# A change to a kernel

A Trainium2 kernel in raw Bass. Each change is traced through the code before it is run; then its result is given, and at the end why.

## The inputs

From the reference program:

~~~python
kernel_name = 'mk_decoder_postln_d1_seqx_r4_e0d5b6'
~~~

The reference program's inputs, by name, type and shape:

~~~text
x: float32 [2, 1024, 256]
ctx_1024: float32 [2, 77, 256]
mask_BxSxS2_ik1: int32 [2, 1024, 77]
L0_attn_Wq: float32 [256, 256]
L0_attn_Wk: float32 [256, 256]
L0_attn_Wv: float32 [256, 256]
L0_xattn_Wq: float32 [256, 256]
L0_xattn_bq: float32 [256]
L0_xattn_Wk: float32 [256, 256]
L0_xattn_bk: float32 [256]
L0_xattn_Wv: float32 [256, 256]
L0_xattn_bv: float32 [256]
L0_xattn_Wo: float32 [256, 256]
L0_xattn_bo: float32 [256]
L0_ffn_Wg: float32 [256, 8]
L0_ffn_bg: float32 [8]
L0_ffn_W1: float32 [8, 256, 512]
L0_ffn_b1: float32 [8, 512]
L0_ffn_W2: float32 [8, 512, 256]
L0_ffn_b2: float32 [8, 256]
L0_ffn_gamma: float32 [256]
L0_ffn_beta: float32 [256]
~~~

## The kernel

This version passes the check below. Parts that the changes do not touch are left out, as marked.

~~~python
from contextlib import ExitStack
import concourse.bass as bass
from concourse import mybir
ALU = mybir.AluOpType
ACT = mybir.ActivationFunctionType
AX_X = mybir.AxisListType.X
F32 = mybir.dt.float32
BF16 = mybir.dt.bfloat16
I32 = mybir.dt.int32
U32 = mybir.dt.uint32
P = 128
B, S, D = 2, 1024, 256
H, HD = 16, 16
SC = 77
NE, F = 8, 512
NT = B * S // P
C2 = D // P
TG = B * S // 512
# ... lines 19 to 25 left out
PR = 8
EPS = 1e-5
INV4 = 0.25
MASKED = -4.0e9
# ... lines 30 to 35 stand in the diff
VROWS = [min(P, HALF * SC - c * P) for c in range(VC)]
V_HEADS = [(c * P // SC, (c * P + VROWS[c] - 1) // SC + 1) for c in range(VC)]
OW = HD + 1
TURNS = [[(h, c) for c in range(VC - 1)] for h in range(2)] + [[(h, VC - 1) for h in range(2)]]
V_RUNS = []
for _h in range(HALF):
# ... lines 42 to 47 left out
MAXROW = 96
KROWS = 98
# ... lines 50 to 59 left out
HT = NT // 2
HB = (2 * S + NE * (P - 1)) // P
XROWS = HB * P
FILLS = 4
# ... lines 64 to 67 left out
FREE = 320
def build(nc, t):
    with ExitStack() as ctx:
        def sb(name, shape, dt=F32):
            return ctx.enter_context(nc.sbuf_tensor(name, shape, dt))
        def sem(name):
            return ctx.enter_context(nc.semaphore(name))
        bank = [ctx.enter_context(nc.psum_tensor(f"bank{i}", [P, 512], F32)) for i in range(4, 8)]
        quad = ctx.enter_context(nc.psum_tensor("quad", [P, 4, 512], F32))
        bank = [quad[:, i, :] for i in range(4)] + [b[:, :] for b in bank]
        scratch = {w: nc.dram_tensor(f"{w}_parts", (2 * B, 3, HD, 2 * GH * S), BF16, kind="Internal").ap()
# ... lines 79 to 83 left out
        ident = sb("ident", [P, P])
# ... lines 85 to 88 left out
        before = sb("before", [P, P])
# ... lines 90 to 105 left out
        ctxT = context.enter_context(nc.sbuf_tensor("ctxT", [P, C2, B * SC], F32))
# ... lines 107 to 145 left out
        def sb1(name, shape, dt=F32):
            return first.enter_context(nc.sbuf_tensor(name, shape, dt))
# ... lines 148 to 163 left out
        def sbe(name, shape, dt=F32):
            return early.enter_context(nc.sbuf_tensor(name, shape, dt))
# ... lines 166 to 176 left out
        def sb2(name, shape, dt=F32):
            return second.enter_context(nc.sbuf_tensor(name, shape, dt))
        x1T = sb2("x1T", [P, C2, 512])
        q2T = sb2("q2T", [P, 2, 512])
        sc2 = sb2("sc2", [P, SR, H, SC])
        max2 = sb2("max2", [P, SR, H])
# ... lines 183 to 189 stand in the diff
        xb = xb32[:, :, :].bitcast(BF16)
        xtag = xb32[:, :, D:XW]
        xbT = sb("xbT", [P, 3, 4, P], BF16)
        hid = sb("hid", [P, 2, FC, P])
# ... lines 194 to 197 left out
        yg = sb("yg", [P, HT, 2, D])
        loaded = {n: sem(n) for n in ("const_loaded", "soon_loaded", "late_loaded")}
        w_loaded = [sem(f"w_loaded{i}") for i in range(3)]
        xT_loaded = [sem(f"xT_loaded{i}") for i in range(TG)]
# ... lines 202 to 218 left out
        q2_ready, q2_done = sem("q2_ready"), sem("q2_done")
        s2_ready, s2_taken, s2_max, s2_shifted, p2_exp = map(sem, ("s2_ready", "s2_taken", "s2_max", "s2_shifted", "p2_exp"))
        p2_turned, pT_done = map(sem, ("p2_turned", "pT_done"))
        o2_ready, o2_recip, o2_scaled, o2_turned, o2T_done = map(sem, ("o2_ready", "o2_recip", "o2_scaled", "o2_turned", "o2T_done"))
        y2_ready, y2_done = sem("y2_ready"), sem("y2_done")
        x2_done, x2_turned, x2T_done, xrow_done, xlow_done = map(sem, ("x2_done", "x2_turned", "x2T_done", "xrow_done", "xlow_done"))
        logits_ready, gap_done, gap_exp, stat_done, mom_done = map(sem, ("logits_ready", "gap_done", "gap_exp", "stat_done", "mom_done"))
        pool_chain, xb_done = sem("pool_chain"), sem("xb_done")
        last_done = sem("last_done")
        logits_taken, constants_set, constants_done = sem("logits_taken"), sem("constants_set"), sem("constants_done")
# ... lines 229 to 240 left out
        yg_loaded = [sem(f"yg_loaded{i}") for i in range(HT // 2)]
        dest_done = sem("dest_done")
        mixed, normed = sem("mixed"), sem("normed")
        tile_loaded = [sem(f"tile_loaded{n}") for n in range(HT)]
        y_weighted, first_scaled, first_done = map(sem, ("y_weighted", "first_scaled", "first_done"))
        block = ctx.enter_context(nc.Block())
# ... lines 247 to 258 stand in the diff
        SPREAD1 = [5 + j // 2 if j < HT else 1 + j for j in range(2 * HT)]
        JOBS = [(g, w, half) for b in range(B) for half in range(2) for g in (2 * b, 2 * b + 1) for w in (0, 1)]
        QK_JOBS, V_JOBS, EARLY_JOBS = 4 * TG, 2 * TG, 8
        QK_BANK = [(4, 5, 0, 1)[n % 4] if n < EARLY_JOBS else 7 for n in range(QK_JOBS)]
# ... lines 263 to 265 left out
        V_BANK = [6 + m % 2 for m in range(V_JOBS)]
# ... lines 267 to 278 left out
        def _(sp):
# ... lines 280 to 283 left out
            for g in range(2):
                load_input(g)
                if g == 0:
                    for i, n in enumerate(("wk", "wv")):
                        sp.dma_start(w_in[n][:, :, :], t[n + "T"].rearrange("(c p) n -> p c n", p=P)).then_inc(w_loaded[i + 1], 16)
                    sp.dma_start(ident[:, :], t["ident"]).then_inc(loaded["const_loaded"], 16)
            def load_late():
# ... lines 291 to 295 left out
                with nc.allow_non_contiguous_dma(reason="the small bias of the experts goes over the partitions"):
                    for dst, src in late:
                        sp.dma_start(dst, src).then_inc(loaded["late_loaded"], 16)
            def store_parts(n):
# ... lines 300 to 302 left out
                for part in range(3):
                    if part == 0:
                        sp.wait_ge(hi_done, n + 1)
                    elif part == 1:
# ... lines 307 to 312 left out
                    dst = scratch[name][b * 2 + half, kept, :, :].rearrange(layout, h=2, s=512)[g % 2]
                    sp.dma_start(dst, parts[:, n % RING, part, :]).then_inc(parts_stored[n % RING], 16)
            def load_group(pair, slot):
                for i in range(RING):
                    sp.wait_ge(parts_stored[i], 48 * (pair + 1))
                for row, part, n in Q_BLOCKS:
                    src = scratch["q"][pair:pair + 1, part:part + n, :, :].rearrange("o r d (h g s) -> g (o r d) h s", h=2, g=2)[slot]
                    sp.dma_start(qstack[slot][row:row + n * HD, :, :, :].rearrange("p h j s -> p h (j s)"), src).then_inc(stack_loaded[slot], 16)
                for row, part, n in K_BLOCKS if pair + slot else ():
                    src = scratch["k"][pair:pair + 1, part:part + n, :, :].rearrange("o r d (g s) -> g (o r d) s", g=2)[slot]
                    sp.dma_start(kstack[slot][row:row + n * HD, :, :].rearrange("p j s -> p (j s)"), src).then_inc(stack_loaded[slot], 16)
# ... lines 324 to 341 left out
            for h, s0, n, c, row in V_RUNS:
                sp.dma_start(vbd[row:row + n, :, :, c, h * OW:h * OW + HD].rearrange("p b h d -> p (b h) d"),
                             v2[s0:s0 + n, :, :].rearrange("p b (h d) -> p (b h) d", h=2)[:, :, h * HD:(h + 1) * HD]).then_inc(v2_placed, 16)
# ... lines 345 to 362 left out
            for dst, src in w_all:
                sp.dma_start(dst[:, :], src).then_inc(w_loaded_all, 16)
            def load_block(m):
                h, i = m // HB, m % HB
                if i == 0:
                    sp.wait_ge(scattered[h], 16 * 2 * HT)
# ... lines 369 to 381 left out
            sp.wait_ge(q2_ready, 2 * TG)
            for m in range(LEAD):
                load_block(m)
            sp.wait_ge(o2_scaled, NT)
# ... lines 386 to 401 left out
        def _(pe):
            def project(n, c):
# ... lines 404 to 410 left out
                mm = pe.matmul(bank[QK_BANK[n]], w_in[("wq", "wk")[w]][:, c, half * P:half * P + P], xT[:, c, g * 512:g * 512 + 512],
                               start=(c == 0), stop=(c == C2 - 1))
                if c == C2 - 1:
                    mm.then_inc(qk_ready, 1)
            def project_v(m, steps):
# ... lines 416 to 426 left out
                for step in steps:
                    i, c = step // C2, step % C2
                    tok = g * 512 + (2 * pair + i) * P
                    mm = pe.matmul(bank[V_BANK[m]][:, i * D:(i + 1) * D], xT[:, c, tok:tok + P], w_in["wv"][:, c, :],
                                   start=(c == 0), stop=(c == C2 - 1))
                if step == 3:
                    mm.then_inc(v_ready, 1)
            def project_k2(half):
# ... lines 435 to 437 left out
                for c in range(C2):
                    mm = pe.matmul(bank[6][:, half * B * SC:(half + 1) * B * SC], w_in["cwk"][:, c, half * P:half * P + P], ctxT[:, c, :],
                                   start=(c == 0), stop=(c == C2 - 1))
                if half:
                    mm.then_inc(cross_ready, 1)
            def project_v2(b):
                for c in range(C2):
                    mm = pe.matmul(bank[7][0:SC, b * D:(b + 1) * D], ctxT[:, c, b * SC:(b + 1) * SC], w_in["cwv"][:, c, :],
                                   start=(c == 0), stop=(c == C2 - 1))
                if b == B - 1:
                    mm.then_inc(cross_ready, 1)
            def max_pair(u, k, p, halves=(0, 1)):
# ... lines 450 to 453 left out
                for e in halves:
                    mm = pe.matmul(bank[2 * (p % 2) + e], q, kstack[slot][0:MAXROW, j, e * 512:e * 512 + 512],
                                   start=True, stop=True)
                if e == 1:
                    mm.then_inc(max_ready, 1)
# ... lines 459 to 467 left out
            def scores(u, k, i):
                slot, half, kt, j = unit_slot(k), k % 2, i // 4, i % 4
                pe.wait_ge(probs_ready, u * STEPS + i + 1)
                mm = pe.matmul(bank[4 + i % 2], kstack[slot][0:KROWS, j, kt * P:kt * P + P],
                               qstack[slot][0:KROWS, half, j, :], start=True, stop=True)
                mm.then_inc(scores_ready, 1)
                return mm
# ... lines 475 to 490 left out
            for p in range(16):
# ... lines 492 to 494 left out
                elif p in (3, 4):
# ... lines 496 to 507 left out
            def turn_x1(g):
                pe.wait_ge(x1_done, g * 4 + 4)
                if g == 0:
                    pe.wait_ge(loaded["late_loaded"], 16 * LATE)
                    pe.wait_ge(max_taken, UNITS * 16 + 2)
# ... lines 513 to 519 stand in the diff
                    tr.then_inc(x1_turned, 1)
            def project_q2(g, half):
                if half == 0:
                    pe.wait_ge(x1T_done, g * 2 + 2)
                for c in range(C2):
                    mm = pe.matmul(bank[Q2_BANK[g] + half], w_in["cwq"][:, c, half * P:half * P + P], x1T[:, c, :], start=(c == 0), stop=(c == C2 - 1))
                mm.then_inc(q2_ready, 1)
            def scores2(n, half):
                g, i = n // 4, n % 4
                if half == 0:
                    if i == 0:
# ... lines 531 to 538 stand in the diff
                                   kbd[rows_, g // 2, half, 2 * e:2 * e + 2, :].rearrange("p h s -> p (h s)"),
                                   start=True, stop=True, skip_group_check=True)
                if half == 1:
                    mm.then_inc(s2_ready, 1)
# ... lines 543 to 585 stand in the diff
                                       start=(c == 0), stop=(c == C2 - 1))
                    mm.then_inc(y2_ready, 1)
            def turn_x2(g):
                pe.wait_ge(x2_done, g * 4 + 4)
                pe.wait_ge(q2_done, min(2 * g + 6, 2 * TG))
                if g == TG - 2:
                    pe.wait_ge(s2_taken, NT)
                    pe.wait_ge(ranks_taken, 1)
                for c in range(C2):
                    for i in range(4):
                        tr = pe.transpose(bank[X2_BANK[g] + c][:, i * P:i * P + P], xres[:, 4 * g + i, c * P:c * P + P], ident[:, :])
                    tr.then_inc(x2_turned, 1)
            def turn_last(c):
                if c == 0:
                    pe.wait_ge(x2_done, NT)
                    pe.wait_ge(tab_done, 1)
                    pe.wait_ge(s2_taken, NT)
                else:
                    pe.wait_ge(x2T_done, 2 * TG - 1)
                for i in range(4):
                    tr = pe.transpose(bank[3][:, i * P:i * P + P], xres[:, NT - 4 + i, c * P:c * P + P], ident[:, :])
                tr.then_inc(x2_turned, 1)
            def logits2(g):
# ... lines 609 to 616 stand in the diff
                                       start=(c == 0), stop=(c == C2 - 1))
                mm.then_inc(logits_ready, 1)
            def rank(g):
                h = g // 2
                pe.wait_ge(chosen_done, g + 1)
                if h:
                    pe.wait_ge(logits_taken, TG)
                if g == 0:
                    pe.wait_ge(constants_done, 2)
                    pe.wait_ge(s2_taken, NT)
                for i in range(4):
                    n = 4 * (g % 2) + i
                    pe.matmul(RANKS[h][:, n, :], before16[:, :], chosen[:, 4 * g + i, :], start=(n == 0), stop=True, skip_group_check=True)
                    later = chosen[:, 4 * g + i:4 * g + i + 1, :].to_broadcast([P, HT - n, NE])
                    mm = pe.matmul(RANKS[h][:, n + 1:HT + 1, :], ones16[:, :], later, start=(n == 0), stop=True, skip_group_check=True)
                mm.then_inc(ranks_ready, 1)
# ... lines 633 to 638 left out
            def turn_out(u):
# ... lines 640 to 642 left out
                for qt in range(4):
                    tr = pe.transpose(bank[7][:, qt * P:qt * P + P], outT[:, qt * P:qt * P + P], ident[:, :])
                tr.then_inc(o_turned, 1)
            def unit(it, k, last):
                u = it * 4 + k
                def ahead(i):
                    if i < STEPS:
                        scores(u, k, i)
                    elif not (last and k == 3):
# ... lines 652 to 666 left out
                for m in range(KT):
# ... lines 668 to 685 left out
                    if last and k == 3:
                        if m == 0:
                            turn_x1(0)
                        elif m == 1:
                            for half in range(2):
                                project_q2(0, half)
                            pe.wait_ge(mask_step, MASK_STEPS)
                        elif m in START2:
                            for half in range(2):
                                scores2(START2.index(m), half)
# ... lines 696 to 706 left out
            for n in range(NT):
                g, i = n // 4, n % 4
                def next_scores(half):
# ... lines 710 to 745 stand in the diff
            def load_start(m):
                h, i = m // HB, m % HB
                if i == 0:
                    pe.wait_ge(start_done, h + 1)
                return pe.value_load(start_of[0:1, h, i:i + 1], min_val=0, max_val=(NE - 1) * P)
            def start_hidden(m):
                if m == 0:
                    pe.wait_ge(w_loaded_all, 16 * len(w_all))
                    pe.wait_ge(s2_taken, NT)
                pe.wait_ge(xbT_done, m + 1)
                if m < 3:
                    pe.wait_ge(logits_taken, max(m + 1, 2))
            def hidden(m, at, steps):
                terms = [(half, part, c) for c in range(C2) for half, part in ((0, 0), (0, 1), (1, 0))]
                for step in steps:
                    fc, k = step // len(terms), step % len(terms)
                    half, part, c = terms[k]
                    mm = pe.matmul(bank[m % 3][:, fc * P:(fc + 1) * P], w1[half][c][fc][:, bass.ds(at, P)],
                                   xbT[:, m % 3, 2 * part + c, :], start=(k == 0), stop=(k == len(terms) - 1))
                    if step == HSTEPS - 1:
                        mm.then_inc(h_ready, 1)
            def start_output(m):
# ... lines 768 to 770 left out
                else:
                    pe.wait_ge(y2_done, NT)
            def output(m, at, step):
                fc, a = step // 2, (hh, hl)[step % 2]
                n = 2 * D if a is hh else D
                mm = pe.matmul(bank[Y_BANK[m % 2]][:, 0:n], a[:, m % 2, fc, :], w2[fc][:, bass.ds(at * (2 * D // P), n)],
                               start=(step == 0), stop=(fc == FC - 1), skip_group_check=True)
                if step == YSTEPS - 1:
                    mm.then_inc(y_ready, 1)
# ... lines 780 to 785 left out
            project_o2(TG - 1)
# ... lines 787 to 811 left out
        def _(dve):
# ... lines 813 to 841 left out
            def negate(u, k):
                m, hi, low = rowmax[:, k % 2, :], negparts[:, k % 2, 0:16], negparts[:, k % 2, 16:32]
                dve.wait_ge(max_taken, u * 16 + 18)
                dve.tensor_scalar(hi, m, -1.0, None, ALU.mult).then_inc(neg_hi, 1)
                dve.wait_ge(neg_hi, u + 1)
                dve.scalar_tensor_tensor(low, m, -1.0, hi, ALU.mult, ALU.subtract).then_inc(neg_parts, 1)
# ... lines 848 to 881 left out
            def root_moments(lo, hi):
                row = [lnv[:, i, lo:hi] for i in range(8)]
                roots[0] += 1
                dve.wait_ge(root_done, roots[0])
                link(dve.tensor_tensor(row[T0], row[ROOT], row[ROOT], ALU.mult))
                link(dve.scalar_tensor_tensor(row[T0], row[T0], -0.5, row[VAR], ALU.mult, ALU.mult))
                link(dve.scalar_tensor_tensor(row[RSTD], row[T0], 1.5, row[ROOT], ALU.add, ALU.mult))
            def moments(lo, hi):
                start_moments(lo, hi)
                root_moments(lo, hi)
            def add_attention(tiles):
                marks = {}
                for n in list(tiles) + [None]:
# ... lines 895 to 906 left out
            def norm_x1(g):
                if g:
                    dve.wait_ge(x1_turned, g * 2)
                    dve.wait_ge(x1b_done, 4 * g)
                for i in range(4):
                    n = g * 4 + i
                    dve.tensor_scalar(x1[:, i, :], xres[:, n, :], lnv[:, MEAN, n:n + 1], lnv[:, RSTD, n:n + 1],
                                      ALU.subtract, ALU.mult).then_inc(x1_done, 1)
            def take(n):
# ... lines 916 to 918 left out
                dve.tensor_tensor(sc2[:, n % SR, :, :].rearrange("p (e h) s -> p e h s", e=4),
                                  quad[:, :, 0:4 * SC].rearrange("p e (h s) -> p e h s", s=SC),
                                  cap[:, n:n + 1, :].rearrange("p o (u s) -> p o u s", u=1).to_broadcast([P, 4, 4, SC]),
                                  ALU.min).then_inc(s2_taken, 1)
# ... lines 923 to 936 stand in the diff
            def last_shift():
                n = NT - 1
                dve.wait_ge(s2_max, n + 1)
                sc = sc2[:, n % SR, :, :]
                dve.tensor_tensor(sc, sc, over_heads(max2[:, n % SR, :]), ALU.subtract).then_inc(last_shifted, 1)
            def residual2(g):
                dve.wait_ge(x1b_done, 4 * g + 4)
                for i in range(5):
                    n = 4 * g + i
                    if i < 4:
                        dve.wait_ge(y2_ready, (n | 1) + 1)
                        dve.tensor_tensor(xres[:, n, :], bank[6 + i // 2][:, (i % 2) * D:(i % 2 + 1) * D], xres[:, n, :], ALU.add).then_inc(y2_done, 1)
                    if i:
                        dve.wait_ge(y2_done, n)
                        bn = dve.bn_stats(stats[:, n - 1, :], xres[:, n - 1, :])
                return bn
            def norm_x2(g):
                for n in range(4 * g, 4 * g + 4):
                    dve.tensor_scalar(xres[:, n, :], xres[:, n, :], lnv[:, MEAN, n:n + 1], lnv[:, RSTD, n:n + 1],
                                      ALU.subtract, ALU.mult).then_inc(x2_done, 1)
            def top_two(g):
                tiles = slice(4 * g, 4 * g + 4)
                dve.wait_ge(logits_ready, g + 1)
                dve.tensor_tensor(logits[:, tiles, :], LOGITS[g].rearrange("p (n e) -> p n e", e=NE),
                                  bg[:, :].rearrange("p (o e) -> p o e", o=1).to_broadcast([P, 4, NE]), ALU.add).then_inc(logits_taken, 1)
                dve.wait_ge(logits_taken, g + 1)
                for n in range(4 * g, 4 * g + 4):
                    mx = dve.max(top[:, n, :], logits[:, n, :])
                link(mx)
                for n in range(4 * g, 4 * g + 4):
                    mx = dve.max_index(topi[:, n, :], top[:, n, :], logits[:, n, :])
                link(mx)
                link(dve.tensor_copy(topf[:, tiles, :], topi[:, tiles, :]))
                for j in range(2):
                    pk = dve.tensor_tensor(pick[:, j, tiles, :], iota[:, 0:NE].rearrange("p (o e) -> p o e", o=1).to_broadcast([P, 4, NE]),
                                           topf[:, tiles, j:j + 1].to_broadcast([P, 4, NE]), ALU.is_equal)
                link(pk)
                dve.tensor_tensor(chosen[:, tiles, :], pick[:, 0, tiles, :], pick[:, 1, tiles, :], ALU.add).then_inc(chosen_done, 1)
                dve.tensor_copy(tag[:, tiles, 0], slots[:, tiles])
                dve.tensor_copy(tag[:, tiles, 1], topf[:, tiles, 0])
            def place(h):
                tiles = slice(HT * h, HT * h + HT)
                count, ends, starts = (blocks[:, i, :] for i in range(3))
                total = ranked[:, HT, :]
# ... lines 981 to 995 left out
                dve.tensor_copy(rowof[:, :, tiles], rowf[:, :, tiles]).then_inc(row_done, 1)
# ... lines 997 to 1001 left out
                dve.tensor_tensor(gw[:, tiles, 0], top[:, tiles, 1], top[:, tiles, 0], ALU.subtract).then_inc(gap_done, 1)
            def weigh(h):
                tiles = slice(HT * h, HT * h + HT)
# ... lines 1005 to 1030 left out
            def mix(g, j=None):
                h = g // 2
                tiles = range(4 * g, 4 * g + 4) if j is None else range(4 * g + 2 * j, 4 * g + 2 * j + 2)
                for n in tiles:
                    if h:
                        dve.wait_ge(tile_loaded[n % HT], 16)
# ... lines 1037 to 1044 left out
            def normalise(u):
                sums = bank[7].rearrange("p (q j c) -> p q j c", q=4, c=VW)
                dve.wait_ge(o_turned, u + 2)
                dve.reciprocal(rden[:, :].rearrange("p (q j) -> p q j", q=4), sums[:, :, :, HD]).then_inc(o_recip, 1)
                dve.wait_ge(o_recip, u + 1)
                inv = rden[:, :].rearrange("p (q j o) -> p q j o", q=4, o=1).to_broadcast([P, 4, GH, HD])
                dst = attn[:, u // 4, u % 4, :, :].rearrange("p q (j d) -> p q j d", d=HD)
                dve.tensor_tensor(dst, sums[:, :, :, 0:HD], inv, ALU.mult).then_inc(o_normed, 1)
            def unit(it, k, last):
# ... lines 1054 to 1067 left out
                elif not (last and k == 3):
                    for p in range(AHEAD):
# ... lines 1070 to 1072 left out
                        elif p == 2 and job is not None:
                            split_mid(job)
                        elif p == 3 and job is not None:
                            split_low(job)
                if last and k == 3:
# ... lines 1078 to 1083 left out
                    norm_x1(1)
                if last and k == 2:
# ... lines 1086 to 1090 left out
                    norm_x1(0)
# ... lines 1092 to 1095 left out
                unit(3, k, True)
            normalise(UNITS - 1)
            for n in range(NT):
                g, i = n // 4, n % 4
# ... lines 1100 to 1130 stand in the diff
            start_moments(NT - 4, NT)
            def group_stats(k, g):
                dve.wait_ge(mixed if k == 0 else normed, g + 1)
                for n in range(4 * g, 4 * g + 4):
                    dve.bn_stats(stats[:, n, :], acc[:, n, :]).then_inc(stat_done, 1)
                dve.wait_ge(stat_done, 4 * ORDER.index((k, g)) + 4)
                start_moments(4 * g, 4 * g + 4)
            def centre(g):
                root_moments(4 * g, 4 * g + 4)
# ... lines 1140 to 1142 left out
            def first_norm(g):
                dve.wait_ge(xb_done, g + 1)
                for n in range(4 * g, 4 * g + 4):
                    ins = dve.scalar_tensor_tensor(acc[:, n, :], acc[:, n, :], lnv[:, RSTD, n:n + 1], xbeta[n // HT][:, n % HT, :], ALU.mult, ALU.add)
                ins.then_inc(normed, 1)
            def last_moments(g):
                lo, hi = 4 * g, 4 * g + 4
                root_moments(lo, hi)
                dve.scalar_tensor_tensor(lnv[:, 6, lo:hi], lnv[:, MEAN, lo:hi], -1.0, lnv[:, RSTD, lo:hi], ALU.mult, ALU.mult).then_inc(mom_done, 1)
            def last_norm(g):
                root_moments(4 * g, 4 * g + 4)
# ... lines 1154 to 1156 left out
            for m in range(BLOCKS):
# ... lines 1158 to 1161 left out
                if m == 0:
                    root_moments(NT - 4, NT)
                    norm_x2(TG - 1)
                    weigh(0)
                elif m == 3:
                    top_two(TG - 1)
                elif m == 5:
                    place(1)
                elif m == 7:
                    weigh(1)
                for g in range(2):
                    if m == MIX[g]:
                        mix(g, 0)
                    elif m == MIX[g] + 1:
                        mix(g, 1)
                    elif m == MIX[g] + 2:
# ... lines 1178 to 1186 left out
            def mix_weighted(g):
                tiles, own = slice(4 * g, 4 * g + 4), slice(4 * (g % 2), 4 * (g % 2) + 4)
                dve.wait_ge(y_weighted, 8)
                link(dve.tensor_tensor(acc[:, tiles, :], yg[:, own, 0, :], yg[:, own, 1, :], ALU.add))
                dve.tensor_tensor(acc[:, tiles, :], acc[:, tiles, :], xres[:, tiles, :], ALU.add).then_inc(mixed, 1)
            def scale_first(g):
                lo, hi = 4 * g, 4 * g + 4
                root_moments(lo, hi)
                dve.scalar_tensor_tensor(lnv[:, 6, lo:hi], lnv[:, MEAN, lo:hi], -1.0, lnv[:, RSTD, lo:hi], ALU.mult, ALU.mult).then_inc(first_scaled, 1)
            def times_gamma(g):
                tiles = slice(4 * g, 4 * g + 4)
                dve.wait_ge(first_done, 4 * (g - 1))
                link(dve.tensor_tensor(acc[:, tiles, :], acc[:, tiles, :], rows["gamma"][:, :].rearrange("p (o d) -> p o d", o=1).to_broadcast([P, 4, D]), ALU.mult))
            def plus_beta(g):
                tiles, own = slice(4 * g, 4 * g + 4), slice(4 * (g % 2), 4 * (g % 2) + 4)
                dve.wait_ge(xb_done, g + 1)
                dve.tensor_tensor(acc[:, tiles, :], acc[:, tiles, :], xbeta[g // 2][:, own, :], ALU.add).then_inc(normed, 1)
# ... lines 1204 to 1219 left out
        def _(act):
            def high(n):
# ... lines 1222 to 1224 left out
                act.activation(parts[:, n % RING, 0, :], bank[QK_BANK[n]], ACT.Copy).then_inc(hi_done, 1)
# ... lines 1226 to 1242 left out
            with nc.allow_non_contiguous_dma(reason="small bias vectors go over the partitions"):
                for dst, src in soon:
                    act.dma_start(dst, src).then_inc(loaded["soon_loaded"], 16)
            act.wait_ge(v_zeroed, 2)
            act.activation(credit[:, 6:7], v_all[:, 0, 0, 0, HD:HD + 1], ACT.Exp)
            for n in range(4):
                high(n)
            for m in range(4):
                high(4 + m)
                keep_values(m)
                if m == 1:
                    for i in range(RING):
                        act.wait_ge(parts_stored[i], 48)
                    for row, part, n in K_BLOCKS:
                        src = scratch["k"][0:1, part:part + n, :, :].rearrange("o r d (g s) -> g (o r d) s", g=2)[0]
                        act.dma_start(kstack[0][row:row + n * HD, :, :].rearrange("p j s -> p (j s)"), src).then_inc(stack_loaded[0], 16)
# ... lines 1259 to 1275 left out
            def keep_turned(n):
                g, i = n // 4, n % 4
                at = slice(n % PT * P, n % PT * P + P)
                if n >= PT:
                    act.wait_ge(o2_ready, n - PT + 1)
                for j, chunks in enumerate(TURNS):
                    m = 3 * n + j
                    act.wait_ge(p2_turned, m + 1)
# ... lines 1284 to 1290 stand in the diff
                    if g:
                        act.wait_ge(q2_ready, g * 2)
                    act.activation(x1T[:, c, :], bank[X1_BANK[g] + c], ACT.Copy).then_inc(x1T_done, 1)
            def keep_q2(g):
                for half in range(2):
                    act.wait_ge(q2_ready, g * 2 + half + 1)
# ... lines 1297 to 1308 stand in the diff
                for c in range(C2):
                    act.wait_ge(x2_turned, 2 * g + c + 1)
                    act.activation(x2T[:, c, :], bank[X2_BANK[g] + c], ACT.Copy).then_inc(x2T_done, 1)
            def keep_high(g):
                for n in range(4 * g, 4 * g + 4):
                    act.activation(xrow[:, n, 0:D], xres[:, n, :], ACT.Copy).then_inc(xrow_done, 1)
            def keep_last(c):
                if c == 0:
                    act.wait_ge(logits_ready, TG - 1)
                act.wait_ge(x2_turned, 2 * (TG - 1) + c + 1)
                act.activation(x2T[:, c, :], bank[3], ACT.Copy).then_inc(x2T_done, 1)
                if c == 1:
                    keep_high(TG - 1)
            def unit(it, k, last):
                u = it * 4 + k
                for i in range(2, STEPS):
# ... lines 1325 to 1327 left out
                    if last and k == 3:
                        if i == 5:
                            keep_x1T(0)
                        elif i == 9:
                            keep_q2(0)
                        elif i == 4 * START2[1] + 5:
                            exp2(0)
                        elif i == 4 * START2[2] + 5:
# ... lines 1336 to 1341 left out
                act.activation(outT[:, :], bank[6], ACT.Copy).then_inc(o_copied, 1)
# ... lines 1343 to 1348 left out
                unit(3, k, True)
            for n in range(NT):
                g, i = n // 4, n % 4
# ... lines 1352 to 1363 stand in the diff
                act.wait_ge(xb_turned, m + 1)
                if m >= 3:
                    act.wait_ge(h_ready, m - 2)
                act.activation(xbT[:, m % 3, :, :], bank[4 + m % 2].bitcast(BF16)[:, 0:4 * P].rearrange("p (c q) -> p c q", q=P), ACT.Copy).then_inc(xbT_done, 1)
# ... lines 1368 to 1376 left out
            def high_hidden(m):
# ... lines 1378 to 1380 left out
                act.activation(hh[:, m % 2, :, :], hid[:, m % 2, :, :], ACT.Copy).then_inc(hh_done, 1)
            def exp_gap(h):
                act.wait_ge(gap_done, h + 1)
                act.activation(gw[:, HT * h:HT * h + HT, 1], gw[:, HT * h:HT * h + HT, 0], ACT.Exp).then_inc(gap_exp, 1)
            def finish_tiles(g, tiles=range(4)):
# ... lines 1386 to 1392 stand in the diff
            for m in range(BLOCKS):
                relu(m)
                if m + 2 < BLOCKS:
# ... lines 1396 to 1399 left out
                elif m == 6:
# ... lines 1401 to 1406 left out
            for n in range(1, HT, 2):
                load_tile(act, n)
            for n in range(NT - 4, NT):
                act.wait_ge(tile_loaded[n % HT], 16)
                for j in range(2):
                    act.activation(yg[:, n % HT, j, :], yg[:, n % HT, j, :], ACT.Copy, scale=gw[:, n, 2 + j:3 + j]).then_inc(y_weighted, 1)
# ... lines 1413 to 1421 left out
        def _(pool):
            pool.memset(v_all[:, :, :, :, HD:HD + 1], 1.0).then_inc(v_zeroed, 1)
            pool.wait_ge(v_zeroed, 1)
            pool.memset(v_all[:, :, :, :, HD + 1:VW], 0.0).then_inc(v_zeroed, 1)
# ... lines 1426 to 1438 left out
            pool.tensor_copy(ident16[:, :], ident[:, :]).then_inc(ones_set, 1)
# ... lines 1440 to 1470 left out
            def fill_sorted(h, i):
                lo, hi = i * HB // FILLS, (i + 1) * HB // FILLS
                pool.dma_start(xs[h].rearrange("(r p) c -> p r c", p=P)[:, lo:hi, :],
                               blank[:, :].rearrange("p (o c) -> p o c", o=1).to_broadcast([P, hi - lo, XW])).then_inc(filled[h], 16)
            WEIGHTS = ((w1raw, w1two, t["w1"].rearrange("e (c p) f -> e p c f", p=P), w1d),
                       (w2raw, w2two, t["w2"].rearrange("e (c p) f -> e p c f", p=P), w2d))
            def fetch_weights(e, k):
                raw, two, src, dst = WEIGHTS[k]
                pool.dma_start(raw[:, :].rearrange("p (c f) -> p c f", c=src.shape[2]), src[e]).then_inc(w_fetched[k], 16)
            def split_weights(e, k):
                raw, two, src, dst = WEIGHTS[k]
# ... lines 1482 to 1492 left out
                pool.dma_start(dst[:, :, e, :], two[:, :, :].rearrange("p h n -> p (h n)").rearrange("p (n q) -> p n q", n=n, q=q)).then_inc(w_stored[k], 16)
# ... lines 1494 to 1506 left out
            def root(k, lo, hi):
                pool.wait_ge(root_wanted, k)
                pool.tensor_tensor(lnv[:, 5, lo:hi], lnv[:, 1, lo:hi], power[:, lo:hi], ALU.pow).then_inc(root_done, 1)
# ... lines 1510 to 1512 left out
            def scatter(n, j):
                h = n // HT
                pool.wait_ge(row_done, h + 1)
                pool.wait_ge(xlow_done, n + 1)
                pool.indirect_dma_start(xs[h], bass.IndirectOffsetOnAxis(ap=rowof[:, j, n:n + 1], axis=0), xsend[:, n, :], None).then_inc(scattered[h], 16)
# ... lines 1518 to 1523 left out
            def low_x2(g):
                for n in range(4 * g, 4 * g + 4):
                    pool.wait_ge(xrow_done, n + 1)
                    pool.tensor_tensor(xrow[:, n, D:2 * D], xres[:, n, :], xrow[:, n, 0:D], ALU.subtract).then_inc(xlow_done, 1)
            root(1, 0, KT)
            for n in range(4):
                add_bias2(n)
# ... lines 1531 to 1550 stand in the diff
            def send_block(m):
                h = m // HB
                pool.wait_ge(y_done, m + 1)
                pool.indirect_dma_start(ys[h], bass.IndirectOffsetOnAxis(ap=dest[:, m % XB:m % XB + 1], axis=0), ysb[:, m % YB, :], None, bounds_check=2 * S - 1, oob_is_err=False).then_inc(ys_stored[m % YB], 16)
# ... lines 1555 to 1562 left out
            for m in range(BLOCKS):
                if m == 1:
                    low_x2(TG - 1)
                send_block(m)
                for j, at in enumerate(SPREAD1):
                    if at == m:
                        pool.wait_ge(h_ready, m + 4)
                        scatter(HT + j // 2, j % 2)
                if m in (HB - 3, HB - 1, HB + 1, HB + 3):
                    add_beta((m - (HB - 3)) // 2)
                for g in range(2):
                    for k, at in enumerate((MIX[g], MIX[g] + 3)):
                        if m == at + 1:
                            root(7 + ORDER.index((k, g)), 4 * g, 4 * g + 4)
            for k, g in ORDER[4:]:
                root(7 + ORDER.index((k, g)), 4 * g, 4 * g + 4)
def kernel(**inputs):
# ... lines 1580 to 1585 left out
    heads = np.concatenate([np.arange(HD) + HD * (4 * e + 2 * half + k) for half in range(2) for e in range(4) for k in range(2)])
    arrays = {
# ... lines 1588 to 1596 left out
        "ident": np.eye(P, dtype=np.float32),
# ... lines 1598 to 1609 left out
~~~

## The check

Each version is built for the chip and then run in the instruction-level simulator with its race detector on. The run must end, and the outputs must be finite and agree with the reference within bounds. A version can fail by a data race, a semaphore race, a deadlock, NaN or inf, wrong values, a read of memory that it has not written, or a refusal by the build. The simulator fills memory that was never written with NaN and refuses most reads of bytes that still belong to an earlier tile.

## Change 1, to the kernel above

~~~diff
--- before.py
+++ after.py
@@ -30,6 +30,7 @@
 NO_CAP = 3.0e38
 SR = 4
 PT = 3
+ON = 3
 FAR = 3
 HALF = H // 2
 VC = -(-HALF * SC // P)
@@ -183,7 +184,7 @@
         inv2 = sb2("inv2", [P, 2, H])
         pT = sb2("pT", [P, 2, VC, PT * P])
         o2T = sb2("o2T", [P, 2, 512])
-        o2n = sb2("o2n", [P, 4, D])
+        o2n = sb2("o2n", [P, ON, D])
         logits = sb2("logits", [P, NT, NE])
         second.close()
         xb32 = sb("xb", [P, XB, XW])
@@ -247,12 +248,11 @@
         ORDER = [(0, 0), (1, 0), (0, 1), (1, 1), (0, 2), (0, 3), (1, 2), (1, 3)]
         X1_BANK, Q2_BANK = [0, 6, 6, 6], [2, 6, 6, 6]
         START2 = (2, 3, 5)
-        LOGITS = [bank[i][:, c:c + 4 * NE] for i, c in ((6, 0), (6, 0), (2, 0), (3, 0))]
+        LOGITS = [bank[i][:, c:c + 4 * NE] for i, c in ((5, FREE), (5, FREE), (2, 0), (3, 0))]
         RANKS = [bank[3][:, c:c + (HT + 1) * NE].rearrange("p (n e) -> p n e", e=NE) for c in (FREE, 128)]
         Y_BANK = (6, 7)
-        SCORED = (10, 14)
         X2_BANK = (6, 6, 2)
-        O2 = [quad[:, half, FREE - 12:FREE - 12 + HALF * OW] for half in range(2)]
+        O2 = bank[5][:, 0:2 * HALF * OW]
         BLOCKS = 2 * HB
         MIX = (HB + 5, HB + 12)
         FETCHED = HB + 9
@@ -513,7 +513,8 @@
                 elif g == 1:
                     pe.wait_ge(o_normed, UNITS + 1)
                 elif g > 1:
-                    pe.wait_ge(y2_done, g * 4 - 4)
+                    pe.wait_ge(y2_done, g * 4 - 8)
+                    pe.wait_ge(x2T_done, 2 * g - 4)
                 for c in range(C2):
                     for i in range(4):
                         tr = pe.transpose(bank[X1_BANK[g] + c][:, i * P:i * P + P], x1[:, i, c * P:c * P + P], ident[:, :])
@@ -531,8 +532,6 @@
                         pe.wait_ge(q2_done, g * 2 + 2)
                     if n:
                         pe.wait_ge(s2_taken, n)
-                    if n >= FAR:
-                        pe.wait_ge(o2_scaled, n - FAR + 1)
                 for e in range(4):
                     rows_ = slice(2 * HD * e, 2 * HD * e + 2 * HD)
                     mm = pe.matmul(bank[e][:, 2 * SC * half:2 * SC * half + 2 * SC], q2T[rows_, half, i * P:i * P + P],
@@ -543,43 +542,44 @@
             def turn_probs(n, between):
                 pe.wait_ge(p2_exp, n + 1)
                 for j, chunks in enumerate(TURNS):
-                    m = 3 * n + j
-                    if m >= 2:
-                        pe.wait_ge(pT_done, m - 1)
+                    if j == 0 and n:
+                        pe.wait_ge(pT_done, 3 * n)
+                        pe.wait_ge(o2T_done, max(n - 2, 0))
+                    elif j == 1 and n:
+                        pe.wait_ge(o2_scaled, n - 1)
+                        pe.wait_ge(logits_taken, max(0, min((n - 5) // 4, 2)))
+                    elif j == 2:
+                        pe.wait_ge(pT_done, 3 * n + 1)
+                        if n >= 2:
+                            turn_o2(n - 2, 2 * P)
                     for k, (half, c) in enumerate(chunks):
                         flat = sc2[:, n % SR, half * HALF:(half + 1) * HALF, :].rearrange("p h s -> p (h s)")
-                        tr = pe.transpose(bank[4 + m % 2][0:VROWS[c], k * P:k * P + P], flat[:, c * P:c * P + VROWS[c]], ident[:, :])
+                        tr = pe.transpose(bank[4 + j % 2][0:VROWS[c], k * P:k * P + P], flat[:, c * P:c * P + VROWS[c]], ident[:, :])
                     tr.then_inc(p2_turned, 1)
                     if j:
                         between(j - 1)
-                    elif n + FAR in SCORED:
-                        logits2(SCORED.index(n + FAR))
             def values2(n):
-                i, b = n % 4, n // 4 // 2
-                pe.wait_ge(pT_done, 3 * n + 3)
-                pe.wait_ge(s2_taken, min(n + FAR, NT))
+                b = n // 4 // 2
+                pe.wait_ge(pT_done, min(3 * n + 5, 3 * NT))
                 if n:
                     pe.wait_ge(o2_scaled, n)
                 for half in range(2):
                     for c in range(VC):
                         lo, hi = (0, HALF) if c == 0 else V_HEADS[c]
-                        mm = pe.matmul(O2[half][:, lo * OW:hi * OW], pT[0:VROWS[c], half, c, n % PT * P:n % PT * P + P],
+                        mm = pe.matmul(O2[:, (half * HALF + lo) * OW:(half * HALF + hi) * OW], pT[0:VROWS[c], half, c, n % PT * P:n % PT * P + P],
                                        vbd[0:VROWS[c], b, half, c, lo * OW:hi * OW], start=(c == 0), stop=(c == VC - 1), skip_group_check=True)
                 mm.then_inc(o2_ready, 1)
-            def turn_o2(g, tiles=range(4)):
-                pe.wait_ge(o2_scaled, 4 * g + tiles[-1] + 1)
-                pe.wait_ge(q2_done, min(2 * g + 4, 2 * TG))
+            def turn_o2(n, at):
+                pe.wait_ge(o2_scaled, n + 1)
+                for half in range(2):
+                    tr = pe.transpose(bank[4][:, at + half * P:at + half * P + P], o2n[:, n % ON, half * P:half * P + P], ident[:, :])
+                tr.then_inc(o2_turned, 1)
+            def project_o2(g):
+                pe.wait_ge(o2T_done, g * 4 + 4)
+                pe.wait_ge(q2_done, min(2 * g + 6, 2 * TG))
                 if g:
                     pe.wait_ge(y2_done, 4 * g)
                     pe.wait_ge(x2T_done, min(2 * g, 2 * TG - 4))
-                    pe.wait_ge(logits_taken, min(g, 2))
-                for half in range(2):
-                    for i in tiles:
-                        tr = pe.transpose(bank[6 + half][:, i * P:i * P + P], o2n[:, i, half * P:half * P + P], ident[:, :])
-                    if tiles[-1] == 3:
-                        tr.then_inc(o2_turned, 1)
-            def project_o2(g):
-                pe.wait_ge(o2T_done, g * 2 + 2)
                 for i in range(4):
                     for c in range(C2):
                         mm = pe.matmul(bank[6 + i // 2][:, (i % 2) * D:(i % 2 + 1) * D], o2T[:, c, i * P:i * P + P], w_in["cwo"][:, c, :],
@@ -609,8 +609,6 @@
                 pe.wait_ge(x2T_done, 2 * g + 2)
                 if g == TG - 2:
                     pe.wait_ge(s2_taken, NT)
-                elif g:
-                    pe.wait_ge(logits_taken, g)
                 for i in range(4):
                     for c in range(C2):
                         mm = pe.matmul(LOGITS[g][:, i * NE:(i + 1) * NE], x2T[:, c, i * P:(i + 1) * P], wg[:, c, :],
@@ -710,36 +708,35 @@
                     if n + FAR < NT:
                         scores2(n + FAR, half)
                 if i == 1 and g < TG - 1:
-                    turn_probs(n, lambda k: None)
-                    values2(n)
-                    turn_x1(g + 1)
-                    for half in range(2):
-                        project_q2(g + 1, half)
+                    turn_probs(n, lambda k: [project_q2(g + 1, half) for half in range(2)] if k == 0 else None)
+                    values2(n - 1)
                     for half in range(2):
                         next_scores(half)
-                    continue
-                turn_probs(n, lambda k: None)
-                if i == 0 and g:
-                    turn_o2(g - 1)
-                values2(n)
-                for half in range(2):
-                    next_scores(half)
-                if i == 0 and g:
+                else:
+                    turn_probs(n, next_scores)
+                    if n:
+                        values2(n - 1)
+                if i == 0 and g > 1:
+                    logits2(g - 2)
+                if i == 0 and g < TG - 1:
+                    turn_x1(g + 1)
+                if i == 1 and g:
                     project_o2(g - 1)
-                if i == 2 and 0 < g < TG - 1:
-                    turn_x2(g - 1)
-                if n == NT - 4:
+                if n == NT - 3:
                     rank(0)
                     rank(1)
-                elif n == NT - 2:
-                    turn_x2(TG - 2)
-                    turn_o2(TG - 1, range(2))
+                if i == 3 and g:
+                    turn_x2(g - 1)
+            values2(NT - 1)
+            pe.wait_ge(pT_done, 3 * NT)
+            turn_o2(NT - 2, 0)
             logits2(TG - 2)
-            turn_o2(TG - 1, range(2, 4))
+            pe.wait_ge(o2T_done, NT - 1)
+            turn_o2(NT - 1, 2 * P)
             def turn_block(m):
                 pe.wait_ge(xb_loaded[m % XB], 16 * (m // XB) + 16)
                 if m < 2:
-                    pe.wait_ge(pT_done, 3 * NT - 1 + m)
+                    pe.wait_ge(o2T_done, NT)
                 for c in range(4):
                     tr = pe.transpose(bank[4 + m % 2].bitcast(BF16)[:, c * P:(c + 1) * P], xb[:, m % XB, c * P:(c + 1) * P], ident16[:, :])
                 tr.then_inc(xb_turned, 1)
@@ -923,14 +920,14 @@
                 dve.wait_ge(s2_taken, n + 1)
                 dve.tensor_reduce(max2[:, n % SR, :], sc2[:, n % SR, :, :], AX_X, ALU.max).then_inc(s2_max, 1)
             def scale2(n):
-                out = quad[:, 0:2, FREE - 12:FREE - 12 + HALF * OW].rearrange("p a (h d) -> p a h d", d=OW)
+                out = O2.rearrange("p (a h d) -> p a h d", a=2, d=OW)
                 inv = inv2[:, n % 2, :].rearrange("p (a h) -> p a h", a=2)
                 dve.wait_ge(o2_ready, n + 1)
                 dve.reciprocal(inv, out[:, :, :, HD]).then_inc(o2_recip, 1)
                 dve.wait_ge(o2_recip, n + 1)
-                if n >= 4:
-                    dve.wait_ge(o2_turned, 2 * (n // 4))
-                dve.tensor_tensor(o2n[:, n % 4, :].rearrange("p (a h d) -> p a h d", a=2, d=HD), out[:, :, :, 0:HD],
+                if n >= ON:
+                    dve.wait_ge(o2_turned, n - ON + 1)
+                dve.tensor_tensor(o2n[:, n % ON, :].rearrange("p (a h d) -> p a h d", a=2, d=HD), out[:, :, :, 0:HD],
                                   inv.rearrange("p a (h o) -> p a h o", o=1).to_broadcast([P, 2, HALF, HD]), ALU.mult).then_inc(o2_scaled, 1)
             def over_heads(v):
                 return v.rearrange("p (h o) -> p h o", o=1).to_broadcast([P, H, SC])
@@ -1100,31 +1097,35 @@
                 if n == 0:
                     dve.wait_ge(o_normed, UNITS + 1)
                     add_attention((KT + 4, KT + 5))
-                scale2(n)
-                if i == 1 and g:
-                    root_moments(4 * g - 4, 4 * g)
-                    norm_x2(g - 1)
+                if i == 1:
+                    scale2(n - 1)
                 if n + FAR < NT:
                     take(n + FAR)
                 if n + FAR == NT - 1:
                     last_shift()
-                if i == 0 and g:
+                if i != 1 and n:
+                    scale2(n - 1)
+                if i == 0 and g > 1:
+                    top_two(g - 2)
+                if i == 2 and g:
                     bn = residual2(g - 1)
                     link(bn)
                     start_moments(4 * g - 4, 4 * g)
                 if n == 3:
                     root_moments(KT, NT)
                     norm_x1(2)
-                if i == 3 and g == 1:
-                    norm_x1(3)
-                if n + FAR in SCORED:
-                    top_two(SCORED.index(n + FAR))
-                if n == NT - 4:
+                elif i == 3:
+                    if g == 1:
+                        norm_x1(3)
+                    root_moments(4 * g - 4, 4 * g)
+                    norm_x2(g - 1)
+                if n == NT - 3:
                     place(0)
                 if n == 2:
                     bn = add_attention((KT + 6, KT + 7))
                     link(bn)
                     start_moments(KT, NT)
+            scale2(NT - 1)
             top_two(TG - 2)
             bn = residual2(TG - 1)
             link(bn)
@@ -1284,7 +1285,11 @@
                     (half, c), k = chunks[0], len(chunks)
                     rows_ = VROWS[c]
                     dst = pT[0:rows_, half, c:c + k, at] if j < 2 else pT[0:rows_, :, c, at]
-                    act.activation(dst, bank[4 + m % 2][0:rows_, 0:k * P].rearrange("p (k q) -> p k q", q=P), ACT.Copy).then_inc(pT_done, 1)
+                    act.activation(dst, bank[4 + j % 2][0:rows_, 0:k * P].rearrange("p (k q) -> p k q", q=P), ACT.Copy).then_inc(pT_done, 1)
+                    if j == 1 and i == 1 and g < TG - 1:
+                        keep_q2(g + 1)
+                if n >= 2:
+                    keep_o2(n - 2, 2 * P)
             def keep_x1T(g):
                 for c in range(C2):
                     act.wait_ge(x1_turned, g * 2 + c + 1)
@@ -1297,12 +1302,12 @@
                     if g:
                         act.wait_ge(s2_ready, g * 4)
                     act.activation(q2T[:, half, :], bank[Q2_BANK[g] + half], ACT.Identity, bias=cbq[:, half:half + 1]).then_inc(q2_done, 1)
-            def keep_o2(g):
-                for half in range(2):
-                    act.wait_ge(o2_turned, g * 2 + half + 1)
-                    if g:
-                        act.wait_ge(y2_ready, g * 4)
-                    act.activation(o2T[:, half, :], bank[6 + half], ACT.Copy).then_inc(o2T_done, 1)
+            def keep_o2(n, at):
+                g, i = n // 4, n % 4
+                act.wait_ge(o2_turned, n + 1)
+                if g:
+                    act.wait_ge(y2_ready, g * 4)
+                act.activation(o2T[:, :, i * P:i * P + P], bank[4][:, at:at + 2 * P].rearrange("p (k q) -> p k q", q=P), ACT.Copy).then_inc(o2T_done, 1)
             def keep_x2(g):
                 if g:
                     act.wait_ge(logits_ready, g)
@@ -1352,12 +1357,9 @@
                 keep_turned(n)
                 if n + FAR - 1 < NT and n < NT - 1:
                     exp2(n + FAR - 1)
-                if i == 0 and g:
-                    keep_o2(g - 1)
-                if i == 1 and g < TG - 1:
+                if i == 0 and g < TG - 1:
                     keep_x1T(g + 1)
-                    keep_q2(g + 1)
-                if i == 2 and g:
+                if i == 3 and g:
                     keep_x2(g - 1)
                     keep_high(g - 1)
             def keep_block(m):
@@ -1386,7 +1388,8 @@
                 act.wait_ge(mom_done, g + 1)
                 for n in [4 * g + i for i in tiles]:
                     act.activation(acc[:, n, :], acc[:, n, :], ACT.Identity, bias=lnv[:, 6, n:n + 1], scale=lnv[:, 2, n:n + 1]).then_inc(out_done, 1)
-            keep_o2(TG - 1)
+            keep_o2(NT - 2, 0)
+            keep_o2(NT - 1, 2 * P)
             keep_block(0)
             keep_block(1)
             exp_gap(0)
@@ -1531,20 +1534,24 @@
             shift(0)
             shift(1)
             shift(2)
-            for n in range(NT - 3):
+            for n in range(NT - 1):
                 g, i = n // 4, n % 4
                 if n + FAR < NT - 1:
                     shift(n + FAR)
-                if i == 0 and g:
+                if i == 2 and g:
                     root(2 + g, 4 * g - 4, 4 * g)
                 if i in (1, 2) and g < TG - 1:
                     add_bias2(4 * g + 2 + 2 * i)
                     add_bias2(4 * g + 3 + 2 * i)
                 if n == 2:
                     root(2, KT, NT)
-                if i == 3 and g:
-                    low_x2(g - 1)
-            for k in range(HT):
+                if i == 0 and g > 1:
+                    low_x2(g - 2)
+                if n == NT - 3:
+                    for k in range(2):
+                        for j in range(2):
+                            scatter(k, j)
+            for k in range(2, HT):
                 for j in range(2):
                     scatter(k, j)
             low_x2(TG - 2)
~~~

### Trace

1. Hunks in order.
- `ON = 3`; `o2n` goes from 4 to 3 tiles, so `logits` starts 1 KiB lower.
- `LOGITS[0..1]` moves from bank 6 to bank 5, columns 320:352; `O2` moves from quad banks 0 and 1 to bank 5, columns 0:272; `SCORED` goes.
- `turn_x1`: weaker `y2_done`, new `x2T_done`. `scores2` loses its `o2_scaled` wait.
- `turn_probs`: banks by `j`, new waits, `turn_o2(n - 2, 2 * P)` inside. `values2`, `turn_o2`, `project_o2`: per-tile counts.
- `logits2` loses `logits_taken`.
- PE main loop reordered, `values2` one tile late. `turn_block` waits `o2T_done`.
- DVE: `scale2` ring and order; `top_two(g - 2)`, `residual2`, `place(0)` moved.
- ACT: `keep_o2` per tile, `keep_q2` inside `keep_turned`. Pool: `root`, `low_x2`, early scatters.

2. Constants: NT=16, TG=4, HALF=8, OW=17, VC=5, VROWS=128,128,128,128,104. `TURNS` has 4, 4 and 2 chunks. So j=0 fills bank 4 columns 0:512, j=1 fills bank 5 columns 0:512, and j=2 writes bank 4 columns 0:256. `O2` is 272 columns, so one matmul output stays in one bank.

3. Bank 4: does `turn_o2` meet an ACT read? At tile n, j=0 waits `pT_done` 3n and `o2T_done` n-2, so the reads of tile n-1 and `keep_o2(n-3)` are over. Before j=2 PE waits `pT_done` 3n+1, so the j=0 copy is over; it then writes columns 256:512 by `turn_o2(n-2)` and columns 0:256. ACT reads j=2 only after `p2_turned`, then runs `keep_o2(n-2)`. PE finishes in issue order, so both writes precede both reads. Tail: `turn_o2(14, 0)` follows `pT_done` 48, and `turn_o2(15, 256)` follows `o2T_done` 15. Bank 4 is ordered.

4. Bank 5, probabilities against `O2`. At tile n, j=1 waits `o2_scaled` n-1, so `scale2(n-2)` has read the last `O2` written. `values2(n-1)` waits `pT_done` min(3n+2, 48), which covers j=0 and j=1 of tile n. For n=8 that is 26; for the last call it is 48. Its own `pT` slot was complete at 24. `values2(n-1)` also waits `o2_scaled` n-1. These two users are separated.

5. Bank 5, logits against the next probabilities. `logits2(0)` runs at n=8. At n=9, j=1 waits `logits_taken` max(0, min((9-5)//4, 2)) = 1, and at n=13 it waits 2. So DVE's logits reads finish before PE rewrites the bank.

6. Bank 5, logits against `scale2`: what separates `logits2(0)` from DVE's read of `O2` for tile 7? PE at n=8 issues `turn_probs(8, next_scores)`, `values2(7)` (`o2_ready` becomes 8), and then `logits2(0)`, with nothing between. The body of `logits2` is printed whole: it waits `x2T_done, 2 * g + 2`, which is 2, and only for g=2 also `s2_taken`. `x2T_done` reaches 2 in `keep_x2(0)`, run by ACT at n=7, and nothing there follows `scale2(7)`. DVE at n=8 runs `take(11)`, then `scale2(7)`, whose `dve.reciprocal(inv, out[:, :, :, HD])` and `tensor_tensor` read bank 5 after `o2_ready` 8.

7. Can another wait order that pair? The `o2_scaled` waits PE has passed by then are n-1 = 7 in `turn_probs(8)` and 7 in `values2(7)`; `scale2(7)` raises it to 8. The next wait for 8 is in `turn_probs(9)`, after `logits2(0)`. From DVE's side, `o2_ready` 8 comes from `values2(7)`, before the logits, and `logits_ready` is waited only in `top_two(0)`, after `scale2(7)`. So neither order is enforced: PE may write columns 320:352 while DVE reads columns 0:272 in the same 128 partitions of bank 5.

8. Does disjointness in columns save it? The Trainium skill's PSUM page states that two engines on one bank and quadrant at once raise a collision even on disjoint columns, and that the hardware does not arbitrate; software must guard by bank. The pair is therefore a conflict. It recurs at n=12 with `logits2(1)` and `scale2(11)`. On some timings `take(11)` delays DVE until the logits have finished, but no semaphore says so.

9. Banks 6 and 7: `turn_x1(2)` at n=4 follows the PE's own `q2_done` 4 wait in `scores2`. `project_q2(2)` at n=5 waits `x1T_done` 6, and `project_o2(0)` waits `q2_done` 6 and `o2T_done` 4. `turn_x2(0)` at n=7 waits `x2_done` 4, after `residual2(0)`. `turn_x1(3)` at n=8 waits `y2_done` 4 and `x2T_done` 2. The chain closes.

10. Deadlock check. At n=5, ACT copies j=1, then `keep_q2(2)` needs `project_q2(2)`, which PE issues in `between(0)` before j=2, and `s2_ready` 8, issued at n=4. `keep_o2(3)` in `keep_turned(5)` gives `o2T_done` 4 for `project_o2(0)`. `keep_o2(4)` at n=6 needs `y2_ready` 4, already issued. `scale2(n)` needs `o2_turned` n-2, from `turn_probs(n-1)`. At i=1, DVE runs `scale2(n-1)` before `take`, matching PE's `values2` before `next_scores`. In the printed lines no cycle appears.

11. Pool and ranks: `low_x2(0)` at n=8 follows `keep_high(0)` at ACT n=7. `rank(1)` at n=13 needs `chosen_done` 2, from `top_two(1)` at DVE n=12, and the scatters at n=13 need `row_done` from `place(0)`. The counts agree. Ring `o2n`: `scale2(3)` waits `o2_turned` 1 before it reuses slot 0.

12. The 1 KiB shift of `logits` may alter which later buffer lies over it; the later allocations and the loading waits are left out, so this stays undecided.

13. Weighing: the counts and rings hold, and the one printed fault is the unordered pair on bank 5, `logits2(0)` written against `scale2(7)` read, first met at n=8 and again at n=12. Whether the accesses coincide depends on timing, but the missing order holds on every schedule. The forecast is a race report for a PSUM bank conflict.

Verdict before the run: it fails with a data race (chance of passing: 17 in 100).

### Result

The version failed with a data race.

~~~text
PsumBankConflict: PSUM bank conflict (core 0): DVE READ(bank5) and the earlier PE WRITE(bank5) both use PSUM bank 1, partitions 0-31, and nothing orders them: the earlier instruction is PE instruction #2028 and engine DVE is only synchronized with PE instructions through #2020.
Prior Instruction I-4098 :  PE Matmult out=[dt.float32@bank5_set+344:[[512, 128], [1, 8]]] in=[dt.float32@wg_set+8:[[16, 128], [1, 8]], dt.float32@wqkv_set+896:[[1536, 128], [1, 128]]] start_tensor_calc=False stop_tensor_calc=True tile_size=(128, 128) tile_position=(0, 0)  update:S[logits_ready]++1
Current Instruction I-9926 : DVE Reciprocal wait:S[o2_ready]>=8 out=[dt.float32@inv2_set+16:[[32, 128], [1, 16]]] in=[dt.float32@bank5_set+16:[[512, 128], [17, 16]]]  update:S[o2_recip]++1
~~~

## Trying a fix

Step 6 found it: `DVE Reciprocal` waiting `o2_ready>=8` is `scale2(7)`; the `PE Matmult` at `bank5_set+344` is `logits2(0)`. `logits2` needs `o2_scaled` 8, then 12. Step 3's tail repeats the slip: `turn_o2(14, 0)` can meet `keep_o2(13)` on bank 4, so it needs `o2T_done` 14.

~~~diff
--- before.py
+++ after.py
@@ -610,4 +610,6 @@
                 if g == TG - 2:
                     pe.wait_ge(s2_taken, NT)
+                elif g < TG - 2:
+                    pe.wait_ge(o2_scaled, 4 * g + 8)
                 for i in range(4):
                     for c in range(C2):
@@ -730,4 +732,5 @@
             values2(NT - 1)
             pe.wait_ge(pT_done, 3 * NT)
+            pe.wait_ge(o2T_done, NT - 2)
             turn_o2(NT - 2, 0)
             logits2(TG - 2)
~~~

`scale2(7)` and `scale2(11)` need only scores and values issued before the logits, so the counts 8 and 12 are reachable and close both pairs. `keep_o2(13)` needs `o2_turned` 14 and `y2_ready` 12, both issued before the tail wait. The remaining risk is a second fault hidden in left-out lines, such as the waits of `take` or the buffers around the shifted `logits`; a pass is likelier. Chance of passing: 79 in 100.

The patched version passed the check.

The patched version passed, so the reported pair is ordered and no deadlock appeared; it was not run on a chip. The `o2_scaled` hunk cures the fault but gives up the overlap of `logits2(0)` and `logits2(1)` with `scale2`. The `o2T_done` hunk was never run alone. The forecast's "need only scores and values issued before the logits" is false: `scale2(7)` and `scale2(11)` also wait for `o2_turned` 5 and 9.

## Why change 1 failed

The deciding rule is that of the Trainium skill's PSUM page: engines are kept apart by bank and quadrant, not by column. The starting kernel kept `LOGITS[0]` and `LOGITS[1]` in bank 6 and `O2` in `quad` banks 0 and 1, so the pair shared no bank.

The tail falls under the same rule, though no run reported it. ACT runs `keep_o2(13, 2 * P)` after the 48th `pT_done`, so that count cannot cover its read of bank 4. The starting kernel turned `o2n` into banks 6 and 7, apart from the probabilities in banks 4 and 5.

By the PSUM page, overlap on trn2 raises a collision and mostly corrupts the read; whether the timing coincides is not run.

The trace in hindsight. The forecast was right. Steps 6 to 8 decided it: no `o2_scaled` 8 before `logits2(0)`, and disjoint columns give no shelter.

Step 3 is false at "Bank 4 is ordered". It tested `turn_o2(14, 0)` against `pT_done` 48 only, and no printed wait for `o2T_done` 14 preceded PE's write. Step 7's "neither order is enforced" holds, and the counts in steps 9 to 11 stand. Step 13's "the one printed fault" is therefore false: the printed lines held two, and the patched version has neither.

Step 12 rested on left-out lines; the patched version keeps `ON = 3` and passes, so the shift caused no fault that the check found.

To carry over. When a change moves two PSUM users into one bank, check that every two accesses to one quadrant of it by different engines, reads against reads included, are ordered by semaphores, columns aside, and repeat it for the tail after the loop, where the last reads may come after the increment waited on.
